# Rescheduled next-tile steps, pair transposes moved to another PSUM bank, and layer-1 and last-layer sums kept in PSUM

A Trainium2 kernel in raw Bass, reviewed for correctness before it was run.

## The reference

~~~python
import numpy as np
import jax
import jax.numpy as jnp
def _softmax(x, axis=-1):
    return jax.nn.softmax(x, axis=axis)
def _gelu(x):
    return jax.nn.gelu(x, approximate=True)
def _silu(x):
    return jax.nn.silu(x)
def _sigmoid(x):
    return jax.nn.sigmoid(x)
def _layernorm(x, axis=-1, eps=1e-05):
    m = jnp.mean(x, axis=axis, keepdims=True)
    v = jnp.var(x, axis=axis, keepdims=True)
    return (x - m) / jnp.sqrt(v + eps)
def _scatter_add(tgt, idx, src, axis=0):
    return tgt.at[idx].add(src)
def _segment_sum(src, seg, n):
    return jax.ops.segment_sum(src, seg, n)
kernel_name = 'mk_rec_standalone_d1_rec_r8_6c65bb'
def setup_inputs(seed: int=0):
    np.random.seed(seed)
    _w = jnp.asarray
    def _rec_inputs():
        import jax
        import jax.numpy as jnp
        _rk = jax.random.key(seed)
        r_dense_x = -0.00338568 + 1.0005 * jax.random.normal(jax.random.fold_in(_rk, 1), (512, 13), jnp.float32)
        r_cat_idx = jnp.stack([jax.random.randint(jax.random.fold_in(jax.random.fold_in(_rk, 2), 0), (512,), 2, 12500, jnp.int32), jax.random.randint(jax.random.fold_in(jax.random.fold_in(_rk, 2), 1), (512,), 1, 99999, jnp.int32), jax.random.randint(jax.random.fold_in(jax.random.fold_in(_rk, 2), 2), (512,), 0, 12500, jnp.int32), jax.random.randint(jax.random.fold_in(jax.random.fold_in(_rk, 2), 3), (512,), 5, 12500, jnp.int32), jax.random.randint(jax.random.fold_in(jax.random.fold_in(_rk, 2), 4), (512,), 20, 99993, jnp.int32), jax.random.randint(jax.random.fold_in(jax.random.fold_in(_rk, 2), 5), (512,), 0, 99993, jnp.int32), jax.random.randint(jax.random.fold_in(jax.random.fold_in(_rk, 2), 6), (512,), 2, 99999, jnp.int32), jax.random.randint(jax.random.fold_in(jax.random.fold_in(_rk, 2), 7), (512,), 2, 99995, jnp.int32), jax.random.randint(jax.random.fold_in(jax.random.fold_in(_rk, 2), 8), (512,), 0, 99999, jnp.int32), jax.random.randint(jax.random.fold_in(jax.random.fold_in(_rk, 2), 9), (512,), 2, 99986, jnp.int32), jax.random.randint(jax.random.fold_in(jax.random.fold_in(_rk, 2), 10), (512,), 4, 99999, jnp.int32), jax.random.randint(jax.random.fold_in(jax.random.fold_in(_rk, 2), 11), (512,), 15, 99999, jnp.int32), jax.random.randint(jax.random.fold_in(jax.random.fold_in(_rk, 2), 12), (512,), 0, 99989, jnp.int32), jax.random.randint(jax.random.fold_in(jax.random.fold_in(_rk, 2), 13), (512,), 5, 99990, jnp.int32), jax.random.randint(jax.random.fold_in(jax.random.fold_in(_rk, 2), 14), (512,), 2, 99996, jnp.int32), jax.random.randint(jax.random.fold_in(jax.random.fold_in(_rk, 2), 15), (512,), 3, 99994, jnp.int32), jax.random.randint(jax.random.fold_in(jax.random.fold_in(_rk, 2), 16), (512,), 0, 99998, jnp.int32), jax.random.randint(jax.random.fold_in(jax.random.fold_in(_rk, 2), 17), (512,), 13, 99998, jnp.int32), jax.random.randint(jax.random.fold_in(jax.random.fold_in(_rk, 2), 18), (512,), 10, 12498, jnp.int32), jax.random.randint(jax.random.fold_in(jax.random.fold_in(_rk, 2), 19), (512,), 0, 99999, jnp.int32), jax.random.randint(jax.random.fold_in(jax.random.fold_in(_rk, 2), 20), (512,), 0, 99995, jnp.int32), jax.random.randint(jax.random.fold_in(jax.random.fold_in(_rk, 2), 21), (512,), 1, 99998, jnp.int32), jax.random.randint(jax.random.fold_in(jax.random.fold_in(_rk, 2), 22), (512,), 1, 99997, jnp.int32), jax.random.randint(jax.random.fold_in(jax.random.fold_in(_rk, 2), 23), (512,), 2, 99989, jnp.int32), jax.random.randint(jax.random.fold_in(jax.random.fold_in(_rk, 2), 24), (512,), 6, 12500, jnp.int32), jax.random.randint(jax.random.fold_in(jax.random.fold_in(_rk, 2), 25), (512,), 2, 99995, jnp.int32)], axis=1)
        return (r_dense_x, r_cat_idx)
    r_dense_x, r_cat_idx = _rec_inputs()
    def _L0_rec_setup():
        import jax, jax.numpy as jnp
        import numpy as np
        N_CAT, N_CONT, E, VOCAB = (26, 13, 128, 12500)
        B = 2048
        DENSE_DIMS = [512, 256]
        TOP_DIMS = [1024, 1024, 512, 256]
        N_PAIRS = (N_CAT + 1) * N_CAT // 2
        TOP_IN = N_PAIRS + E
        def _dense_params(key, dims):
            Ws, bs, ks = ([], [], jax.random.split(key, len(dims) - 1))
            for i, k in enumerate(ks):
                fan_in, fan_out = (dims[i], dims[i + 1])
                Ws.append(jax.random.normal(k, (fan_in, fan_out), jnp.float32) / np.sqrt(fan_in).astype(np.float32))
                bs.append(jnp.zeros((fan_out,), jnp.float32))
            return (Ws, bs)
        key = jax.random.key(seed)
        k_x, k_i, k_e, k_b, k_t = jax.random.split(key, 5)
        dense_x = jax.random.normal(k_x, (B, N_CONT), jnp.float32)
        cat_idx = jax.random.randint(k_i, (B, N_CAT), 0, VOCAB, jnp.int64)
        emb_table = jax.random.normal(k_e, (N_CAT, VOCAB, E), jnp.float32) * 0.01
        (Wd1, Wd2, Wdf), (bd1, bd2, bdf) = _dense_params(k_b, [N_CONT] + DENSE_DIMS + [E])
        (Wt1, Wt2, Wt3, Wt4, Wo), (bt1, bt2, bt3, bt4, bo) = _dense_params(k_t, [TOP_IN] + TOP_DIMS + [1])
        return dict(dense_x=dense_x, cat_idx=cat_idx, emb_table=emb_table, Wd1=Wd1, bd1=bd1, Wd2=Wd2, bd2=bd2, Wdf=Wdf, bdf=bdf, Wt1=Wt1, bt1=bt1, Wt2=Wt2, bt2=bt2, Wt3=Wt3, bt3=bt3, Wt4=Wt4, bt4=bt4, Wo=Wo, bo=bo)
    _L0_rec_all = _L0_rec_setup()
    _L0_rec_in = {k: v for k, v in _L0_rec_all.items() if k in ('emb_table', 'Wd1', 'bd1', 'Wd2', 'bd2', 'Wdf', 'bdf', 'Wt1', 'bt1', 'Wt2', 'bt2', 'Wt3', 'bt3', 'Wt4', 'bt4', 'Wo', 'bo')}
    del _L0_rec_all
    return {'r_dense_x': r_dense_x, 'r_cat_idx': r_cat_idx, 'L0_rec_emb_table': _L0_rec_in['emb_table'], 'L0_rec_Wd1': _L0_rec_in['Wd1'], 'L0_rec_bd1': _L0_rec_in['bd1'], 'L0_rec_Wd2': _L0_rec_in['Wd2'], 'L0_rec_bd2': _L0_rec_in['bd2'], 'L0_rec_Wdf': _L0_rec_in['Wdf'], 'L0_rec_bdf': _L0_rec_in['bdf'], 'L0_rec_Wt1': _L0_rec_in['Wt1'], 'L0_rec_bt1': _L0_rec_in['bt1'], 'L0_rec_Wt2': _L0_rec_in['Wt2'], 'L0_rec_bt2': _L0_rec_in['bt2'], 'L0_rec_Wt3': _L0_rec_in['Wt3'], 'L0_rec_bt3': _L0_rec_in['bt3'], 'L0_rec_Wt4': _L0_rec_in['Wt4'], 'L0_rec_bt4': _L0_rec_in['bt4'], 'L0_rec_Wo': _L0_rec_in['Wo'], 'L0_rec_bo': _L0_rec_in['bo']}
def reference(r_dense_x, r_cat_idx, L0_rec_emb_table, L0_rec_Wd1, L0_rec_bd1, L0_rec_Wd2, L0_rec_bd2, L0_rec_Wdf, L0_rec_bdf, L0_rec_Wt1, L0_rec_bt1, L0_rec_Wt2, L0_rec_bt2, L0_rec_Wt3, L0_rec_bt3, L0_rec_Wt4, L0_rec_bt4, L0_rec_Wo, L0_rec_bo):
    import jax
    import jax.numpy as jnp
    def _L0_rec_ref(dense_x, cat_idx, emb_table, Wd1, bd1, Wd2, bd2, Wdf, bdf, Wt1, bt1, Wt2, bt2, Wt3, bt3, Wt4, bt4, Wo, bo):
        import jax, jax.numpy as jnp
        import numpy as np
        N_CAT, N_CONT, E, VOCAB = (26, 13, 128, 12500)
        B = 2048
        DENSE_DIMS = [512, 256]
        TOP_DIMS = [1024, 1024, 512, 256]
        N_PAIRS = (N_CAT + 1) * N_CAT // 2
        TOP_IN = N_PAIRS + E
        def _dense_params(key, dims):
            Ws, bs, ks = ([], [], jax.random.split(key, len(dims) - 1))
            for i, k in enumerate(ks):
                fan_in, fan_out = (dims[i], dims[i + 1])
                Ws.append(jax.random.normal(k, (fan_in, fan_out), jnp.float32) / np.sqrt(fan_in).astype(np.float32))
                bs.append(jnp.zeros((fan_out,), jnp.float32))
            return (Ws, bs)
        fm = emb_table[jnp.arange(N_CAT)[None, :], cat_idx]
        h = jax.nn.relu(dense_x @ Wd1 + bd1)
        h = jax.nn.relu(h @ Wd2 + bd2)
        dense = jax.nn.relu(h @ Wdf + bdf)
        Z = jnp.concatenate([fm, dense[:, None, :]], axis=1)
        S = jnp.einsum('bie,bje->bij', Z, Z)
        iu, ju = np.triu_indices(N_CAT + 1, k=1)
        interactions = S[:, iu, ju]
        x = jnp.concatenate([interactions, dense], axis=-1)
        x = jax.nn.relu(x @ Wt1 + bt1)
        x = jax.nn.relu(x @ Wt2 + bt2)
        x = jax.nn.relu(x @ Wt3 + bt3)
        x = jax.nn.relu(x @ Wt4 + bt4)
        return jax.nn.sigmoid(x @ Wo + bo)
    y = _L0_rec_ref(r_dense_x, r_cat_idx, L0_rec_emb_table, L0_rec_Wd1, L0_rec_bd1, L0_rec_Wd2, L0_rec_bd2, L0_rec_Wdf, L0_rec_bdf, L0_rec_Wt1, L0_rec_bt1, L0_rec_Wt2, L0_rec_bt2, L0_rec_Wt3, L0_rec_bt3, L0_rec_Wt4, L0_rec_bt4, L0_rec_Wo, L0_rec_bo)
    return y
_drawn_inputs = setup_inputs
def setup_inputs(seed=0):
    import zlib
    import numpy as np
    out = dict(_drawn_inputs(seed))
    spreads = {'L0_rec_bd1': (0.0, 0.8),
     'L0_rec_bd2': (0.0, 0.8),
     'L0_rec_bdf': (0.0, 0.8),
     'L0_rec_bt1': (0.0, 0.731),
     'L0_rec_bt2': (0.0, 0.285),
     'L0_rec_bt3': (0.0, 0.524),
     'L0_rec_bt4': (0.0, 0.8)}
    factors = {'r_dense_x': 4.758,
     'L0_rec_emb_table': 8.0,
     'L0_rec_Wd1': 5.207,
     'L0_rec_Wd2': 5.439,
     'L0_rec_Wdf': 3.865,
     'L0_rec_Wt1': 4.142,
     'L0_rec_Wt2': 2.74,
     'L0_rec_Wt3': 4.233,
     'L0_rec_Wt4': 3.12,
     'L0_rec_Wo': 4.006}
    for name, (base, spread) in spreads.items():
        noise = np.random.default_rng([zlib.crc32(name.encode()), seed]).standard_normal(out[name].shape)
        drawn = base * np.exp(spread * noise) if base else spread * noise
        out[name] = jnp.asarray(drawn.astype(out[name].dtype))
    for name, factor in factors.items():
        out[name] = (out[name] * factor).astype(out[name].dtype)
    return out
~~~

## The kernel before

This version passed the check below.

~~~python
import concourse.bass as bass
from concourse import mybir
from contextlib import ExitStack
F32 = mybir.dt.float32
F32R = mybir.dt.float32r
I32 = mybir.dt.int32
U32 = mybir.dt.uint32
ALU = mybir.AluOpType
ACT = mybir.ActivationFunctionType
P = 128
N_CAT, N_CONT, E, VOCAB = 26, 13, 128, 12500
BATCH = 512
TILES = BATCH // P
BOT = [N_CONT, 512, 256, E]
NZ = N_CAT + 1
HALF = NZ // 2
PAIRS = NZ * HALF
PAIR_CHUNKS = 3
IC = NZ // PAIR_CHUNKS
PC = IC * HALF
TOP = [PAIRS + E, 1024, 1024, 512, 256]
M1, M2, M3 = (n // P for n in TOP[1:4])
HALF2 = TOP[2] // 2
Q = 4
GROUPS = P // Q
HALF_G = GROUPS // 2
GATHERS = TILES * N_CAT
BLOCK = 13
ZG = 4
Z_BANKS = [(n, min(ZG, N_CAT - n)) for n in range(0, N_CAT, ZG)]
NB = len(Z_BANKS)
SAMPLES = [(n + k) * P // N_CAT for n, k in Z_BANKS]
READY = [0] + [m // Q for m in SAMPLES]
RING = 40
PRODUCTS_2, PRODUCTS_3 = 6 * M1, 3 * M2
AT_2, AT_3 = M1, M1 + PRODUCTS_2
STEPS = {
    2: [("t", 0)], 5: [("g", 0)], 6: [("t", 1)], AT_2 + 4: [("g", 1)], AT_2 + 10: [("t", 2)], AT_2 + 18: [("g", 2)],
    AT_2 + 27: [("t", 3)], AT_2 + 36: [("g", 3)], AT_2 + 42: [("t", 4)], AT_3 + 2: [("g", 4)], AT_3 + 5: [("t", 5)],
    AT_3 + 10: [("t", 6)], AT_3 + 13: [("g", 5)], AT_3 + 15: [("g", 6)],
}
TURN_3, LAYER_4 = 0, 3
TURN_2 = (PRODUCTS_2 // 2 + 6, 6)
SPLIT_3 = (10, 20, 34, 44)
SPLITS = M1 + M2 // 2
COLS = {}
_at = 0
for _name, _n in (("bd1", 4), ("bd2", 2), ("bdf", 1), ("bt1", M1), ("bo", 1)):
    COLS[_name] = _at
    _at += _n
N_SMALL = _at
ROW2, ROW3, ROW4, ROWO = 0, TOP[2], TOP[2] + TOP[3], TOP[2] + TOP[3] + TOP[4]
N_ROWS = ROWO + TOP[4]
def at_least(engine, sem, n):
    if n > 0:
        engine.wait_ge(sem, n)
def build(nc, x_t, cat_idx, emb, small, rows_in, wd1, wd2, wdf, wt1, wt2, wt3, wt4, out):
    ctx = ExitStack()
    with ctx:
        def sb(name, shape, dt=F32, where=ctx):
            return where.enter_context(nc.sbuf_tensor(name, shape, dt))
        def pb(name, shape, dt=F32):
            return ctx.enter_context(nc.psum_tensor(name, shape, dt))
        def sem(name):
            return ctx.enter_context(nc.semaphore(name))
        w1 = sb("w1", [P, PAIR_CHUNKS, TOP[1]])
        w2h = sb("w2h", [P, M1, TOP[2]], F32R)
        w3h = sb("w3h", [P, M2, TOP[3]], F32R)
        with ExitStack() as whole:
            w2 = sb("w2", [P, M1, TOP[2]], where=whole)
            w3 = sb("w3", [P, M2, TOP[3]], where=whole)
        w2l = sb("w2l", [P, M1, TOP[2]], F32R)
        w3l = sb("w3l", [P, M2, TOP[3]], F32R)
        w4 = sb("w4", [P, M3, TOP[4]])
        sm = sb("sm", [P, N_SMALL])
        bc = sb("bc", [P, N_ROWS])
        rows = sb("rows", [P, RING, E])
        zt = sb("zt", [P, GROUPS, Q, 32])
        raw = sb("raw", [P, 2, HALF2])
        xt = sb("xt", [P, PAIR_CHUNKS, P])
        dense_t = sb("dense_t", [P, BATCH])
        pre = sb("pre", [P, TILES, M1, P])
        ident = sb("ident", [P, P])
        row_of = sb("row_of", [P, GATHERS], I32)
        act = sb("act", [P, 2, HALF2])
        a3 = sb("a3", [P, M3, P])
        z4 = sb("z4", [P, 2, TOP[4]])
        logits = sb("logits", [P, TILES])
        probs = sb("probs", [TILES, P])
        table_warm = sb("table_warm", [P, 1])
        with ExitStack() as start:
            xb = sb("xb", [P, NZ + HALF, 32], where=start)
            with ExitStack() as first:
                wdf_sb = sb("wdf_sb", [P, 2, BOT[3]], where=first)
                idx = sb("idx", [P, GATHERS], I32, where=first)
                idx_clip = sb("idx_clip", [P, GATHERS], I32, where=first)
                idx_neg = sb("idx_neg", [P, GATHERS], I32, where=first)
                place = sb("place", [P, BLOCK], I32, where=first)
                of_26 = sb("of_26", [P, 2, BLOCK], I32, where=first)
                base = sb("base", [P, 2, BLOCK], I32, where=first)
            xp = sb("xp", [P, NZ, HALF], where=start)
            sb("gap", [P, 2 * M1 * P - 32 * (NZ + HALF) - PAIRS], where=start)
            w1d = sb("w1d", [P, TOP[1]], where=start)
            wd2_sb = sb("wd2_sb", [P, 4, BOT[2]], where=start)
        a1h = sb("a1h", [P, M1, P], F32R)
        a1l = sb("a1l", [P, M1, P], F32R)
        a2h = sb("a2h", [P, M2, P], F32R)
        a2l = sb("a2l", [P, M2, P], F32R)
        xc = act[:, 0, :][0:N_CONT, :]
        wd1_sb = a3[:].rearrange("p a b -> p (a b)")[0:N_CONT, :]
        flat_pre = pre[:].rearrange("p t m b -> p (t m b)")
        h1 = flat_pre[:, 0:4 * BATCH].rearrange("p (m b) -> p m b", m=4)
        h2 = flat_pre[:, 4 * BATCH:6 * BATCH].rearrange("p (m b) -> p m b", m=2)
        tp = pb("tp", [P, 2, 512])
        ft = pb("ft", [P, 2, 512])
        gp = pb("gp", [P, 2, 512])
        mp = pb("mp", [P, 2, 512])
        idx_in = sem("idx_in")
        bottom_in = sem("bottom_in")
        small_in = sem("small_in")
        wd2_in = sem("wd2_in")
        w1d_in = sem("w1d_in")
        w1_in = [sem(f"w1_in{c}") for c in range(PAIR_CHUNKS)]
        w4_in = sem("w4_in")
        rows_sem = sem("rows_sem")
        w_in = [sem(f"w_in{n}") for n in range(SPLITS)]
        place_made = sem("place_made")
        base_step = sem("base_step")
        ident_made = sem("ident_made")
        zeroed = sem("zeroed")
        idx_step = sem("idx_step")
        gathered = [[sem(f"gathered{p}_{b}") for b in range(NB)] for p in range(2)]
        bot_ready = sem("bot_ready")
        bot_out = sem("bot_out")
        pre_ready = sem("pre_ready")
        pre_out = sem("pre_out")
        w_hi = sem("w_hi")
        w_lo = sem("w_lo")
        ft_ready = sem("ft_ready")
        zt_act = sem("zt_act")
        zt_dve = sem("zt_dve")
        zt_dense = sem("zt_dense")
        gram_ready = sem("gram_ready")
        xb_ready = sem("xb_ready")
        xp_act = sem("xp_act")
        xp_dve = sem("xp_dve")
        pairs_ready = sem("pairs_ready")
        xt_ready = sem("xt_ready")
        l1_ready = sem("l1_ready")
        l1_out = sem("l1_out")
        a1_hi = sem("a1_hi")
        a1_lo = sem("a1_lo")
        l2_ready = sem("l2_ready")
        a2_hi = sem("a2_hi")
        a2_lo = sem("a2_lo")
        l3_ready = sem("l3_ready")
        raw_ready = sem("raw_ready")
        turned = sem("turned")
        a3_ready = sem("a3_ready")
        l4_ready = sem("l4_ready")
        z4_ready = sem("z4_ready")
        logits_ready = sem("logits_ready")
        probs_ready = sem("probs_ready")
        row_ready = sem("row_ready")
        out_done = sem("out_done")
        def bias(name, m):
            return sm[:, COLS[name] + m:COLS[name] + m + 1]
        def sums(n):
            return gp[:, :, 0:HALF_G * NZ].rearrange("p r (k j) -> p j r k", k=HALF_G)[:, 0:n, :, :]
        def pairs_of(i0, n):
            flat = xb[:].rearrange("p a b -> p (a b)")
            return bass.AP(tensor=flat.tensor, offset=flat.offset + 33 * i0 + 32, ap=[list(flat.ap[0]), [33, n], [32, HALF]])
        def bank_pieces(n):
            b = n % NB
            at, end = Z_BANKS[b][0] * P, (Z_BANKS[b][0] + Z_BANKS[b][1]) * P
            first, last = -(-at // N_CAT), end // N_CAT
            samples = zt[:].rearrange("p g q f -> p (g q) f")
            bank = ft[:, n % 2, :]
            pieces = [(samples[:, first:last, 0:N_CAT], bank[:, first * N_CAT - at:last * N_CAT - at].rearrange("p (s f) -> p s f", f=N_CAT))]
            if at % N_CAT:
                pieces.append((samples[:, first - 1, at % N_CAT:N_CAT], bank[:, 0:N_CAT - at % N_CAT]))
            if end % N_CAT:
                pieces.append((samples[:, last, 0:end % N_CAT], bank[:, last * N_CAT - at:end - at]))
            return pieces
        def steps(t, place):
            return STEPS.get(place, ()) if t < TILES - 1 else ()
        def pairs_bank(t):
            return ft[0:PC, NB * (t + 1) % 2, 0:PAIR_CHUNKS * P]
        def split_weights(n):
            if n < M1:
                return [w[:, n, :] for w in (w2, w2h, w2l)]
            k = 2 * (n - M1)
            return [w[:, k:k + 2, :].rearrange("p k n -> p (k n)") for w in (w3, w3h, w3l)]
        block = ctx.enter_context(nc.Block())
        @block.sync
        def _(sp):
            sp.dma_start(idx[:], cat_idx).then_inc(idx_in, 16)
            sp.dma_start(wd1_sb[:], wd1).then_inc(bottom_in, 16)
            sp.dma_start(xc[:], x_t).then_inc(bottom_in, 16)
            sp.dma_start(sm[:], small).then_inc(small_in, 16)
            sp.dma_start(wd2_sb[:], wd2.rearrange("(k p) n -> p k n", p=P)).then_inc(wd2_in, 16)
            sp.wait_ge(idx_step, 4)
            sp.dma_start(wdf_sb[:], wdf.rearrange("(k p) n -> p k n", p=P)).then_inc(wd2_in, 16)
            def load_to_split(n):
                dst = split_weights(n)[0]
                if n < M1:
                    src = wt2[n * P:(n + 1) * P, :]
                else:
                    k = 2 * (n - M1)
                    src = wt3[k * P:(k + 2) * P, :].rearrange("(k p) n -> p k n", p=P)
                    dst = dst.rearrange("p (k n) -> p k n", k=2)
                sp.dma_start(dst, src).then_inc(w_in[n], 16)
            load_to_split(0)
            sp.dma_start(w1d[:], wt1[PAIRS:PAIRS + E, :]).then_inc(w1d_in, 16)
            for n in range(1, M1):
                if n >= 3:
                    sp.wait_ge(w_in[n - 2], 16)
                load_to_split(n)
            for c in range(PAIR_CHUNKS):
                if c < 2:
                    sp.wait_ge(w_in[M1 - 2 + c], 16)
                else:
                    sp.wait_ge(w1_in[0], 16)
                sp.dma_start(w1[0:PC, c, :], wt1[c * PC:(c + 1) * PC, :]).then_inc(w1_in[c], 16)
            sp.wait_ge(gathered[0][NB - 1], 16 * Z_BANKS[NB - 1][1])
            sp.dma_start(bc[:], bass.AP(tensor=rows_in.tensor, offset=rows_in.offset, ap=[[0, P], [1, N_ROWS]])).then_inc(rows_sem, 16)
            for n in range(M1, SPLITS):
                if n >= M1 + 1:
                    at_least(sp, rows_sem if n == M1 + 1 else w_in[n - 2], 16)
                load_to_split(n)
            sp.dma_start(w4[:], wt4.rearrange("(k p) n -> p k n", p=P)).then_inc(w4_in, 16)
            sp.wait_ge(probs_ready, 1)
            sp.dma_start(out.rearrange("(t p) o -> t (p o)", p=P), probs[:]).then_inc(out_done, 16)
            sp.wait_ge(out_done, 16)
        @block.gpsimd
        def _(pool):
            pool.iota(place[:], pattern=[[P, BLOCK]], base=0, channel_multiplier=1).then_inc(place_made, 1)
            pool.memset(ident[:], 0.0).then_inc(ident_made, 1)
            pool.wait_ge(ident_made, 1)
            pool.affine_select(out=ident[:], in_=ident[:], compare_op=ALU.not_equal, fill=1.0, base=0,
                               pattern=[[-1, P]], channel_multiplier=1).then_inc(ident_made, 1)
            pool.wait_ge(idx_step, 4)
            for n in range(GATHERS):
                t, f = divmod(n, N_CAT)
                if n >= RING:
                    before, was = divmod(n - RING, N_CAT)
                    pool.wait_ge(ft_ready, NB * before + was // ZG + 1)
                pool.indirect_dma_start(
                    out=rows[:, n % RING, :], out_offset=None, in_=emb.rearrange("c v e -> (c v) e"),
                    in_offset=bass.IndirectOffsetOnAxis(ap=row_of[:, n:n + 1].bitcast(U32), axis=0),
                ).then_inc(gathered[t % 2][f // ZG], 16)
        @block.tensor
        def _(pe):
            def bottom():
                pe.wait_ge(bottom_in, 32)
                n = 0
                for m in range(4):
                    at_least(pe, bot_out, n - 1)
                    pe.matmul(mp[:, n % 2, :], wd1_sb[:, m * P:(m + 1) * P], xc[:], start=True, stop=True).then_inc(bot_ready, 1)
                    n += 1
                pe.wait_ge(wd2_in, 32)
                for m in range(2):
                    at_least(pe, bot_out, n - 1)
                    for k in range(4):
                        if m == 0:
                            pe.wait_ge(bot_out, k + 1)
                        last = pe.matmul(mp[:, n % 2, :], wd2_sb[:, k, m * P:(m + 1) * P], h1[:, k, :], start=(k == 0), stop=(k == 3))
                    last.then_inc(bot_ready, 1)
                    n += 1
                for k in range(2):
                    pe.wait_ge(bot_out, 4 + k + 1)
                    last = pe.matmul(mp[:, n % 2, :], wdf_sb[:, k, :], h2[:, k, :], start=(k == 0), stop=(k == 1))
                last.then_inc(bot_ready, 1)
            def dense_products(m):
                if m == 0:
                    pe.wait_ge(bot_out, 7)
                elif m >= 2:
                    pe.wait_ge(pre_out, m - 1)
                pe.matmul(mp[:, (m + 1) % 2, :], w1d[:, m * P:(m + 1) * P], dense_t[:], start=True, stop=True).then_inc(pre_ready, 1)
            def transpose_bank(t, b):
                n = NB * t + b
                first, count = Z_BANKS[b]
                pe.wait_ge(gathered[t % 2][b], 16 * count * (t // 2 + 1))
                at_least(pe, zt_dve if n % 2 else zt_act, n // 2)
                for k in range(count):
                    last = pe.transpose(ft[:, n % 2, k * P:(k + 1) * P], rows[:, (N_CAT * t + first + k) % RING, :], ident[:])
                last.then_inc(ft_ready, 1)
            def grams(t, b):
                n = NB * t + b
                if b == 0:
                    pe.wait_ge(zt_dense, t + 1)
                    at_least(pe, xb_ready, 2 * t)
                pe.wait_ge(zt_dve if n % 2 else zt_act, n // 2 + 1)
                if b > 0:
                    pe.wait_ge(zt_act if n % 2 else zt_dve, (n - 1) // 2 + 1)
                for g in range(READY[b], READY[b + 1]):
                    r, k = divmod(g, HALF_G)
                    for q in range(Q):
                        last = pe.matmul(gp[32 * q:32 * (q + 1), r, NZ * k:NZ * (k + 1)], zt[:, g, q, :], zt[:, g, q, 0:NZ],
                                         start=True, stop=True)
                if b == NB - 1:
                    last.then_inc(gram_ready, 1)
            def next_tile(t, place):
                for step, b in steps(t, place):
                    if step == "t":
                        transpose_bank(t + 1, b)
                    else:
                        grams(t + 1, b)
            def transpose_pairs(t):
                for c in range(PAIR_CHUNKS):
                    if c == 0:
                        pe.wait_ge(xp_act, t + 1)
                    if c == 1:
                        pe.wait_ge(xp_dve, t + 1)
                    src = xp[:, IC * c:IC * (c + 1), :].rearrange("p i d -> p (i d)")
                    last = pe.transpose(pairs_bank(t)[:, c * P:(c + 1) * P], src, ident[:])
                last.then_inc(pairs_ready, 1)
            def layer_1(t):
                for m in range(M1):
                    next_tile(t, m)
                    if m == 0:
                        pe.wait_ge(xt_ready, t + 1)
                    for k in range(PAIR_CHUNKS):
                        last = pe.matmul(tp[:, m // 4, (m % 4) * P:(m % 4 + 1) * P], w1[0:PC, k, m * P:(m + 1) * P], xt[0:PC, k, :],
                                         start=(k == 0), stop=(k == PAIR_CHUNKS - 1))
                    if m % 4 == 3:
                        last.then_inc(l1_ready, 1)
                    if t > 0 and m == TURN_3:
                        turn(t - 1, 2)
                    if t > 0 and m == LAYER_4:
                        layer_4(t - 1)
            def turn(t, h):
                pe.wait_ge(raw_ready, 3 * t + h + 1)
                for c in range(4):
                    last = pe.transpose(tp[:, min(h, 1), c * P:(c + 1) * P], raw[:, h % 2, c * P:(c + 1) * P], ident[:])
                last.then_inc(turned, 1)
            def layer_2(t):
                if t == 0:
                    pe.wait_ge(w_lo, M1)
                for n in range(PRODUCTS_2):
                    next_tile(t, AT_2 + n)
                    if n == TURN_2[0]:
                        turn(t, 0)
                    if n == PRODUCTS_2 // 2:
                        at_least(pe, z4_ready, t)
                    h, k, part = n // (3 * M1), n % (3 * M1) // 3, n % 3
                    cols = slice(h * HALF2, (h + 1) * HALF2)
                    if h == 0 and k % 4 == 0 and part == 0:
                        pe.wait_ge(a1_hi, 2 * t + k // 4 + 1)
                    if h == 0 and k % 4 == 0 and part == 2:
                        pe.wait_ge(a1_lo, 2 * t + k // 4 + 1)
                    a, w = ((a1h, w2h), (a1h, w2l), (a1l, w2h))[part]
                    last = pe.matmul(mp[:, h, :], a[:, k, :], w[:, k, cols], start=(k == 0 and part == 0), stop=(k == M1 - 1 and part == 2))
                    if k == M1 - 1 and part == 2:
                        last.then_inc(l2_ready, 1)
            def layer_3(t):
                for n in range(PRODUCTS_3):
                    next_tile(t, AT_3 + n)
                    if n == TURN_2[1]:
                        turn(t, 1)
                    k, part = n // 3, n % 3
                    if t == 0 and k % 2 == 0 and part == 0:
                        pe.wait_ge(w_lo, M1 + k // 2 + 1)
                    if k % 4 == 0 and part == 0:
                        pe.wait_ge(a2_hi, 2 * t + k // 4 + 1)
                    if k % 4 == 0 and part == 2:
                        pe.wait_ge(a2_lo, 2 * t + k // 4 + 1)
                    a, w = ((a2h, w3h), (a2h, w3l), (a2l, w3h))[part]
                    last = pe.matmul(mp[:, 0, :], a[:, k, :], w[:, k, :], start=(n == 0), stop=(n == PRODUCTS_3 - 1))
                last.then_inc(l3_ready, 1)
            def layer_4(t):
                if t == 0:
                    pe.wait_ge(w4_in, 16)
                for k in range(M3):
                    if t < TILES - 1 and k == 0:
                        pe.wait_ge(a3_ready, t + 1)
                    if t == TILES - 1 and k % 2 == 0:
                        pe.wait_ge(a3_ready, t + 1 + k // 2)
                    last = pe.matmul(mp[:, 1, 0:TOP[4]], a3[:, k, :], w4[:, k, :], start=(k == 0), stop=(k == M3 - 1))
                last.then_inc(l4_ready, 1)
            def keep_busy(n):
                pe.wait_ge(w_hi, 1)
                for _ in range(n):
                    pe.matmul(tp[:, 0, :], w2h[:, 0, 0:P], w2h[:, 0, 0:HALF2], start=True, stop=True)
            bottom()
            pe.wait_ge(ident_made, 2)
            transpose_bank(0, 0)
            transpose_bank(0, 1)
            pe.wait_ge(w1d_in, 16)
            dense_products(0)
            dense_products(1)
            transpose_bank(0, 2)
            pe.wait_ge(zeroed, 1)
            grams(0, 0)
            grams(0, 1)
            dense_products(2)
            dense_products(3)
            transpose_bank(0, 3)
            grams(0, 2)
            dense_products(4)
            dense_products(5)
            transpose_bank(0, 4)
            grams(0, 3)
            dense_products(6)
            transpose_bank(0, 5)
            grams(0, 4)
            dense_products(7)
            keep_busy(3)
            grams(0, 5)
            transpose_bank(0, 6)
            grams(0, 6)
            keep_busy(6)
            transpose_pairs(0)
            keep_busy(2)
            for c in range(PAIR_CHUNKS):
                pe.wait_ge(w1_in[c], 16)
            pe.wait_ge(pre_out, M1)
            for t in range(TILES):
                layer_1(t)
                layer_2(t)
                layer_3(t)
                if t < TILES - 1:
                    transpose_pairs(t + 1)
            t = TILES - 1
            for h in range(2):
                pe.wait_ge(raw_ready, 3 * t + 2 + h + 1)
                for c in range(2):
                    last = pe.transpose(tp[:, h, c * P:(c + 1) * P], raw[:, 0, (2 * h + c) * P:(2 * h + c + 1) * P], ident[:])
                last.then_inc(turned, 1)
            layer_4(t)
            pe.wait_ge(logits_ready, TILES)
            pe.transpose(gp[0:TILES, 0, 0:P], logits[:], ident[:]).then_inc(row_ready, 1)
        @block.scalar
        def _(sc):
            def split_hi(n):
                weights, high, _ = split_weights(n)
                sc.wait_ge(w_in[n], 16)
                sc.copy(high, weights).then_inc(w_hi, 1)
            def bottom_out(n):
                name, m, dst = (("bd1", n, h1[:, n, :]) if n < 4 else ("bd2", n - 4, h2[:, n - 4, :]) if n < 6 else ("bdf", 0, dense_t[:]))
                sc.wait_ge(bot_ready, n + 1)
                sc.activation(dst, mp[:, n % 2, :], ACT.Relu, bias=bias(name, m)).then_inc(bot_out, 1)
            def dense_products_out(m):
                sc.wait_ge(pre_ready, m + 1)
                sc.activation(pre[:, :, m, :], mp[:, (m + 1) % 2, :].rearrange("p (t b) -> p t b", t=TILES), ACT.Identity,
                              bias=bias("bt1", m)).then_inc(pre_out, 1)
            def features(t, b):
                n = NB * t + b
                if n % 2 == 0:
                    sc.wait_ge(ft_ready, n + 1)
                    for dst, src in bank_pieces(n):
                        last = sc.copy(dst, src)
                    last.then_inc(zt_act, 1)
                if b == 0:
                    sc.wait_ge(ft_ready, n + 1)
                    if t == 0:
                        sc.wait_ge(bot_out, 7)
                    sc.copy(zt[:, :, :, N_CAT].rearrange("p g q -> p q g"),
                            dense_t[:, t * P:(t + 1) * P].rearrange("p (q g) -> p q g", q=Q)).then_inc(zt_dense, 1)
            def next_tile(t, place):
                for step, b in steps(t, place):
                    if step == "t":
                        features(t + 1, b)
            def pairs_out(t):
                sc.wait_ge(xb_ready, 2 * t + 1)
                sc.copy(xp[:, 0:NZ - HALF, :], pairs_of(0, NZ - HALF)).then_inc(xp_act, 1)
                sc.wait_ge(pairs_ready, t + 1)
                sc.copy(xt[0:PC, :, :].rearrange("p c b -> p (c b)"), pairs_bank(t)).then_inc(xt_ready, 1)
            def layer_1_hi(t, h):
                sc.wait_ge(l1_out, 2 * t + h + 1)
                sc.activation(a1h[:, 4 * h:4 * h + 4, :].rearrange("p m b -> p (m b)"), act[:, h, :], ACT.Relu).then_inc(a1_hi, 1)
            def layer_2_hi(t, h):
                sc.wait_ge(turned, 3 * t + h + 1)
                sc.activation(a2h[:, 4 * h:4 * h + 4, :].rearrange("p m b -> p (m b)"), tp[:, h, :], ACT.Relu).then_inc(a2_hi, 1)
            def relu_3(t):
                sc.wait_ge(turned, 3 * t + 3)
                sc.activation(a3[:].rearrange("p m b -> p (m b)"), tp[:, 1, :], ACT.Relu).then_inc(a3_ready, 1)
            sc.wait_ge(ident_made, 2)
            sc.activation(table_warm[:], ident[:, 0:1], ACT.Sigmoid)
            sc.wait_ge(small_in, 16)
            for n in range(4):
                bottom_out(n)
            split_hi(0)
            split_hi(1)
            bottom_out(4)
            split_hi(2)
            split_hi(3)
            bottom_out(5)
            split_hi(4)
            bottom_out(6)
            features(0, 0)
            dense_products_out(0)
            dense_products_out(1)
            features(0, 2)
            split_hi(5)
            dense_products_out(2)
            dense_products_out(3)
            split_hi(6)
            dense_products_out(4)
            dense_products_out(5)
            split_hi(7)
            features(0, 4)
            dense_products_out(6)
            dense_products_out(7)
            features(0, 6)
            pairs_out(0)
            for t in range(TILES):
                for m in range(M1):
                    next_tile(t, m)
                    if t > 0 and m == TURN_3:
                        relu_3(t - 1)
                    if m == M1 - 2:
                        layer_1_hi(t, 0)
                layer_1_hi(t, 1)
                for n in range(PRODUCTS_2):
                    next_tile(t, AT_2 + n)
                    if t == 0 and n in SPLIT_3:
                        split_hi(M1 + SPLIT_3.index(n))
                    if n == TURN_2[0]:
                        layer_2_hi(t, 0)
                for n in range(PRODUCTS_3):
                    next_tile(t, AT_3 + n)
                    if n == TURN_2[1]:
                        layer_2_hi(t, 1)
                if t < TILES - 1:
                    pairs_out(t + 1)
            t = TILES - 1
            for h in range(2):
                sc.wait_ge(turned, 3 * t + 2 + h + 1)
                sc.activation(a3[:, 2 * h:2 * h + 2, :].rearrange("p m b -> p (m b)"), tp[:, h, 0:2 * P], ACT.Relu).then_inc(a3_ready, 1)
            sc.wait_ge(row_ready, 1)
            sc.activation(probs[:], gp[0:TILES, 0, 0:P], ACT.Sigmoid, bias=bias("bo", 0)[0:TILES, :]).then_inc(probs_ready, 1)
        @block.vector
        def _(ve):
            ve.wait_ge(place_made, 1)
            ve.tensor_scalar(of_26[:, 0, :], place[:], 2521.0, None, ALU.mult).then_inc(base_step, 1)
            ve.wait_ge(base_step, 1)
            ve.tensor_scalar(of_26[:, 1, :], of_26[:, 0, :], 16, None, ALU.logical_shift_right).then_inc(base_step, 1)
            ve.wait_ge(base_step, 2)
            ve.scalar_tensor_tensor(out=base[:, 0, :], in0=of_26[:, 1, :], scalar=float(-N_CAT), in1=place[:], op0=ALU.mult,
                                    op1=ALU.add).then_inc(base_step, 1)
            ve.wait_ge(base_step, 3)
            ve.tensor_scalar(base[:, 1, :], base[:, 0, :], float(VOCAB), None, ALU.mult).then_inc(base_step, 1)
            ve.wait_ge(idx_in, 16)
            ve.tensor_scalar(idx_clip[:], idx[:], float(-VOCAB), float(VOCAB - 1), ALU.max, ALU.min).then_inc(idx_step, 1)
            ve.wait_ge(idx_step, 1)
            ve.tensor_scalar(idx_neg[:], idx_clip[:], 0.0, float(VOCAB), ALU.is_lt, ALU.mult).then_inc(idx_step, 1)
            ve.wait_ge(idx_step, 2)
            ve.tensor_tensor(idx[:], idx_clip[:], idx_neg[:], ALU.add).then_inc(idx_step, 1)
            ve.wait_ge(idx_step, 3)
            ve.wait_ge(base_step, 4)
            ve.tensor_tensor(row_of[:].rearrange("p (k c) -> p k c", c=BLOCK), idx[:].rearrange("p (k c) -> p k c", c=BLOCK),
                             base[:, 1:2, :].to_broadcast([P, GATHERS // BLOCK, BLOCK]), ALU.add).then_inc(idx_step, 1)
            ve.memset(zt[:, :, :, NZ:32], 0.0).then_inc(zeroed, 1)
            def split_lo(n):
                weights, high, low = split_weights(n)
                ve.wait_ge(w_hi, n + 1)
                ve.tensor_tensor(low, weights, high.bitcast(F32), ALU.subtract).then_inc(w_lo, 1)
            def features(t, b):
                n = NB * t + b
                if n % 2:
                    ve.wait_ge(ft_ready, n + 1)
                    for dst, src in bank_pieces(n):
                        last = ve.tensor_copy(dst, src)
                    last.then_inc(zt_dve, 1)
            def next_tile(t, place):
                for step, b in steps(t, place):
                    if step == "t":
                        features(t + 1, b)
            def turn_sums(t):
                ve.wait_ge(gram_ready, t + 1)
                for x, n in ((xb[:, 0:NZ, :], NZ), (xb[:, NZ:NZ + HALF, :], HALF)):
                    ve.transpose(x, sums(n)).then_inc(xb_ready, 1)
                ve.wait_ge(xb_ready, 2 * (t + 1))
                ve.tensor_copy(xp[:, NZ - HALF:NZ, :], pairs_of(NZ - HALF, HALF)).then_inc(xp_dve, 1)
            def layer_1_sum(t, h):
                ve.wait_ge(l1_ready, 2 * t + h + 1)
                ve.tensor_tensor(act[:, h, :], tp[:, h, :], pre[:, t, 4 * h:4 * h + 4, :].rearrange("p m b -> p (m b)"), ALU.add).then_inc(l1_out, 1)
            def layer_1_lo(t, h):
                ve.wait_ge(a1_hi, 2 * t + h + 1)
                ve.scalar_tensor_tensor(out=a1l[:, 4 * h:4 * h + 4, :].rearrange("p m b -> p (m b)"), in0=act[:, h, :], scalar=0.0,
                                        in1=a1h[:, 4 * h:4 * h + 4, :].rearrange("p m b -> p (m b)").bitcast(F32),
                                        op0=ALU.max, op1=ALU.subtract).then_inc(a1_lo, 1)
            def layer_2_sum(t, h):
                ve.wait_ge(l2_ready, 2 * t + h + 1)
                ve.tensor_tensor(raw[:, h, :], mp[:, h, :], bc[:, ROW2 + h * HALF2:ROW2 + (h + 1) * HALF2], ALU.add).then_inc(raw_ready, 1)
            def layer_2_lo(t, h):
                ve.wait_ge(a2_hi, 2 * t + h + 1)
                ve.scalar_tensor_tensor(out=a2l[:, 4 * h:4 * h + 4, :].rearrange("p m b -> p (m b)"), in0=tp[:, h, :], scalar=0.0,
                                        in1=a2h[:, 4 * h:4 * h + 4, :].rearrange("p m b -> p (m b)").bitcast(F32),
                                        op0=ALU.max, op1=ALU.subtract).then_inc(a2_lo, 1)
            def layer_3_sum(t):
                ve.wait_ge(l3_ready, t + 1)
                ve.tensor_tensor(raw[:, 0, :], mp[:, 0, :], bc[:, ROW3:ROW3 + TOP[3]], ALU.add).then_inc(raw_ready, 1)
            def last_layers(t):
                ve.wait_ge(l4_ready, t + 1)
                ve.tensor_tensor(z4[:, 0, :], mp[:, 1, 0:TOP[4]], bc[:, ROW4:ROW4 + TOP[4]], ALU.add).then_inc(z4_ready, 1)
                ve.wait_ge(z4_ready, t + 1)
                ve.scalar_tensor_tensor(out=z4[:, 1, :], in0=z4[:, 0, :], scalar=0.0, in1=bc[:, ROWO:ROWO + TOP[4]], op0=ALU.max,
                                        op1=ALU.mult, accum_out=logits[:, t:t + 1]).then_inc(logits_ready, 1)
            for n in range(5):
                split_lo(n)
            features(0, 1)
            split_lo(5)
            features(0, 3)
            split_lo(6)
            split_lo(7)
            features(0, 5)
            turn_sums(0)
            for t in range(TILES):
                for m in range(M1):
                    next_tile(t, m)
                    if m == M1 // 2 - 1:
                        layer_1_sum(t, 0)
                    if m == M1 - 2:
                        layer_1_lo(t, 0)
                layer_1_sum(t, 1)
                layer_1_lo(t, 1)
                if t == 0:
                    ve.wait_ge(rows_sem, 16)
                if t > 0:
                    last_layers(t - 1)
                for n in range(PRODUCTS_2):
                    if n == PRODUCTS_2 // 2:
                        layer_2_sum(t, 0)
                    next_tile(t, AT_2 + n)
                    if t == 0 and n - 2 in SPLIT_3:
                        split_lo(M1 + SPLIT_3.index(n - 2))
                    if n == TURN_2[0]:
                        layer_2_lo(t, 0)
                layer_2_sum(t, 1)
                for n in range(PRODUCTS_3):
                    next_tile(t, AT_3 + n)
                    if n == TURN_2[1]:
                        layer_2_lo(t, 1)
                if t < TILES - 1:
                    turn_sums(t + 1)
                    layer_3_sum(t)
            t = TILES - 1
            ve.wait_ge(l3_ready, t + 1)
            for h in range(2):
                ve.tensor_tensor(raw[:, 0, 2 * h * P:2 * (h + 1) * P], mp[:, 0, 2 * h * P:2 * (h + 1) * P],
                                 bc[:, ROW3 + 2 * h * P:ROW3 + 2 * (h + 1) * P], ALU.add).then_inc(raw_ready, 1)
            last_layers(t)
def pair_rows():
    rows = []
    for i in range(NZ):
        for d in range(1, HALF + 1):
            lo, hi = sorted((i, (i + d) % NZ))
            rows.append(lo * (2 * NZ - lo - 1) // 2 + hi - lo - 1)
    return rows
def kernel(**inputs):
    import numpy as np
    import concourse.bacc as bacc
    from concourse.bass_utils import run_bass_kernel_spmd as run
    a = {k.replace("L0_rec_", ""): np.asarray(v) for k, v in inputs.items()}
    small = np.concatenate([np.broadcast_to(a[n], (P, 1)) if n == "bo" else a[n].reshape(-1, P).T for n in COLS], axis=1)
    order = pair_rows() + list(range(PAIRS, PAIRS + E))
    flat = a["r_cat_idx"].reshape(TILES, Q, GROUPS, N_CAT).transpose(0, 2, 1, 3).reshape(GATHERS, P)
    laid_out = {
        "x_t": a["r_dense_x"].T, "cat_idx": flat.T, "emb": a["emb_table"], "small": small,
        "rows": np.concatenate([a[n].reshape(1, -1) for n in ("bt2", "bt3", "bt4", "Wo")], axis=1), "wd1": a["Wd1"], "wd2": a["Wd2"], "wdf": a["Wdf"],
        "wt1": a["Wt1"][order], "wt2": a["Wt2"], "wt3": a["Wt3"], "wt4": a["Wt4"],
    }
    nc = bacc.Bacc("TRN2", target_bir_lowering=False, num_devices=1, dynamic_dma_scratch_size=8192)
    arrays, args = {}, []
    for name, x in laid_out.items():
        x = np.ascontiguousarray(x)
        arrays[f"in_{name}"] = x
        args.append(nc.dram_tensor(f"in_{name}", x.shape, mybir.dt.from_np(x.dtype), kind="ExternalInput").ap())
    args.append(nc.dram_tensor("out_0", (BATCH, 1), F32, kind="ExternalOutput").ap())
    build(nc, *args)
    r = run(nc, [arrays], core_ids=[0])
    return r.results[0]["out_0"]
~~~

## The change

The change fills the tensor engine's stream better by coalescing the next tile's Gram products into three larger groups, starting its first transpose earlier, and running the pair transposes inside layer 3. To free the `ft` banks for that, the pair transposes now land in `mp` bank 1. The layer-1 sum and the layer-4 bias add are done in place in PSUM, which removes the `act` buffer and half of `z4`. The low-part weight split is cut into quarter-row pieces.

~~~diff
--- before.py
+++ after.py
@@ -34,16 +34,18 @@
 RING = 40
 PRODUCTS_2, PRODUCTS_3 = 6 * M1, 3 * M2
 AT_2, AT_3 = M1, M1 + PRODUCTS_2
 STEPS = {
-    2: [("t", 0)], 5: [("g", 0)], 6: [("t", 1)], AT_2 + 4: [("g", 1)], AT_2 + 10: [("t", 2)], AT_2 + 18: [("g", 2)],
-    AT_2 + 27: [("t", 3)], AT_2 + 36: [("g", 3)], AT_2 + 42: [("t", 4)], AT_3 + 2: [("g", 4)], AT_3 + 5: [("t", 5)],
-    AT_3 + 10: [("t", 6)], AT_3 + 13: [("g", 5)], AT_3 + 15: [("g", 6)],
+    6: [("t", 1, 1)], AT_2 + 4: [("g", 0, 1)], AT_2 + 10: [("t", 2, 2)], AT_2 + 27: [("t", 3, 3)],
+    AT_2 + 36: [("g", 2, 3)], AT_2 + 40: [("t", 4, 4)], AT_3 + 1: [("t", 5, 5)], AT_3 + 7: [("t", 6, 6)],
+    AT_3 + 11: [("g", 4, 6)], AT_3 + 22: [("p", 0, 0)],
 }
+FIRST_STEP = (2, 0, 0)
 TURN_3, LAYER_4 = 0, 3
 TURN_2 = (PRODUCTS_2 // 2 + 6, 6)
 SPLIT_3 = (10, 20, 34, 44)
 SPLITS = M1 + M2 // 2
+PIECE = TOP[2] // 4
 COLS = {}
 _at = 0
 for _name, _n in (("bd1", 4), ("bd2", 2), ("bdf", 1), ("bt1", M1), ("bo", 1)):
     COLS[_name] = _at
@@ -81,11 +83,10 @@
         dense_t = sb("dense_t", [P, BATCH])
         pre = sb("pre", [P, TILES, M1, P])
         ident = sb("ident", [P, P])
         row_of = sb("row_of", [P, GATHERS], I32)
-        act = sb("act", [P, 2, HALF2])
         a3 = sb("a3", [P, M3, P])
-        z4 = sb("z4", [P, 2, TOP[4]])
+        z4 = sb("z4", [P, TOP[4]])
         logits = sb("logits", [P, TILES])
         probs = sb("probs", [TILES, P])
         table_warm = sb("table_warm", [P, 1])
         with ExitStack() as start:
@@ -105,9 +106,9 @@
         a1h = sb("a1h", [P, M1, P], F32R)
         a1l = sb("a1l", [P, M1, P], F32R)
         a2h = sb("a2h", [P, M2, P], F32R)
         a2l = sb("a2l", [P, M2, P], F32R)
-        xc = act[:, 0, :][0:N_CONT, :]
+        xc = raw[:, 0, :][0:N_CONT, :]
         wd1_sb = a3[:].rearrange("p a b -> p (a b)")[0:N_CONT, :]
         flat_pre = pre[:].rearrange("p t m b -> p (t m b)")
         h1 = flat_pre[:, 0:4 * BATCH].rearrange("p (m b) -> p m b", m=4)
         h2 = flat_pre[:, 4 * BATCH:6 * BATCH].rearrange("p (m b) -> p m b", m=2)
@@ -182,11 +183,13 @@
             if end % N_CAT:
                 pieces.append((samples[:, last, 0:end % N_CAT], bank[:, last * N_CAT - at:end - at]))
             return pieces
         def steps(t, place):
-            return STEPS.get(place, ()) if t < TILES - 1 else ()
-        def pairs_bank(t):
-            return ft[0:PC, NB * (t + 1) % 2, 0:PAIR_CHUNKS * P]
+            if t == TILES - 1:
+                return ()
+            return [("t", 0, 0)] if place == FIRST_STEP[t] else STEPS.get(place, ())
+        def pairs_bank():
+            return mp[0:PC, 1, 0:PAIR_CHUNKS * P]
         def split_weights(n):
             if n < M1:
                 return [w[:, n, :] for w in (w2, w2h, w2l)]
             k = 2 * (n - M1)
@@ -284,37 +287,39 @@
                 at_least(pe, zt_dve if n % 2 else zt_act, n // 2)
                 for k in range(count):
                     last = pe.transpose(ft[:, n % 2, k * P:(k + 1) * P], rows[:, (N_CAT * t + first + k) % RING, :], ident[:])
                 last.then_inc(ft_ready, 1)
-            def grams(t, b):
+            def grams(t, a, b):
                 n = NB * t + b
-                if b == 0:
+                if a == 0:
                     pe.wait_ge(zt_dense, t + 1)
                     at_least(pe, xb_ready, 2 * t)
                 pe.wait_ge(zt_dve if n % 2 else zt_act, n // 2 + 1)
                 if b > 0:
                     pe.wait_ge(zt_act if n % 2 else zt_dve, (n - 1) // 2 + 1)
-                for g in range(READY[b], READY[b + 1]):
+                for g in range(READY[a], READY[b + 1]):
                     r, k = divmod(g, HALF_G)
                     for q in range(Q):
                         last = pe.matmul(gp[32 * q:32 * (q + 1), r, NZ * k:NZ * (k + 1)], zt[:, g, q, :], zt[:, g, q, 0:NZ],
                                          start=True, stop=True)
                 if b == NB - 1:
                     last.then_inc(gram_ready, 1)
             def next_tile(t, place):
-                for step, b in steps(t, place):
+                for step, a, b in steps(t, place):
                     if step == "t":
                         transpose_bank(t + 1, b)
+                    elif step == "g":
+                        grams(t + 1, a, b)
                     else:
-                        grams(t + 1, b)
+                        transpose_pairs(t + 1)
             def transpose_pairs(t):
                 for c in range(PAIR_CHUNKS):
                     if c == 0:
                         pe.wait_ge(xp_act, t + 1)
                     if c == 1:
                         pe.wait_ge(xp_dve, t + 1)
                     src = xp[:, IC * c:IC * (c + 1), :].rearrange("p i d -> p (i d)")
-                    last = pe.transpose(pairs_bank(t)[:, c * P:(c + 1) * P], src, ident[:])
+                    last = pe.transpose(pairs_bank()[:, c * P:(c + 1) * P], src, ident[:])
                 last.then_inc(pairs_ready, 1)
             def layer_1(t):
                 for m in range(M1):
                     next_tile(t, m)
@@ -390,26 +395,26 @@
             dense_products(0)
             dense_products(1)
             transpose_bank(0, 2)
             pe.wait_ge(zeroed, 1)
-            grams(0, 0)
-            grams(0, 1)
+            grams(0, 0, 0)
+            grams(0, 1, 1)
             dense_products(2)
             dense_products(3)
             transpose_bank(0, 3)
-            grams(0, 2)
+            grams(0, 2, 2)
             dense_products(4)
             dense_products(5)
             transpose_bank(0, 4)
-            grams(0, 3)
+            grams(0, 3, 3)
             dense_products(6)
             transpose_bank(0, 5)
-            grams(0, 4)
+            grams(0, 4, 4)
             dense_products(7)
             keep_busy(3)
-            grams(0, 5)
+            grams(0, 5, 5)
             transpose_bank(0, 6)
-            grams(0, 6)
+            grams(0, 6, 6)
             keep_busy(6)
             transpose_pairs(0)
             keep_busy(2)
             for c in range(PAIR_CHUNKS):
@@ -418,10 +423,8 @@
             for t in range(TILES):
                 layer_1(t)
                 layer_2(t)
                 layer_3(t)
-                if t < TILES - 1:
-                    transpose_pairs(t + 1)
             t = TILES - 1
             for h in range(2):
                 pe.wait_ge(raw_ready, 3 * t + 2 + h + 1)
                 for c in range(2):
@@ -457,19 +460,19 @@
                         sc.wait_ge(bot_out, 7)
                     sc.copy(zt[:, :, :, N_CAT].rearrange("p g q -> p q g"),
                             dense_t[:, t * P:(t + 1) * P].rearrange("p (q g) -> p q g", q=Q)).then_inc(zt_dense, 1)
             def next_tile(t, place):
-                for step, b in steps(t, place):
+                for step, _, b in steps(t, place):
                     if step == "t":
                         features(t + 1, b)
             def pairs_out(t):
                 sc.wait_ge(xb_ready, 2 * t + 1)
                 sc.copy(xp[:, 0:NZ - HALF, :], pairs_of(0, NZ - HALF)).then_inc(xp_act, 1)
                 sc.wait_ge(pairs_ready, t + 1)
-                sc.copy(xt[0:PC, :, :].rearrange("p c b -> p (c b)"), pairs_bank(t)).then_inc(xt_ready, 1)
+                sc.copy(xt[0:PC, :, :].rearrange("p c b -> p (c b)"), pairs_bank()).then_inc(xt_ready, 1)
             def layer_1_hi(t, h):
                 sc.wait_ge(l1_out, 2 * t + h + 1)
-                sc.activation(a1h[:, 4 * h:4 * h + 4, :].rearrange("p m b -> p (m b)"), act[:, h, :], ACT.Relu).then_inc(a1_hi, 1)
+                sc.activation(a1h[:, 4 * h:4 * h + 4, :].rearrange("p m b -> p (m b)"), tp[:, h, :], ACT.Relu).then_inc(a1_hi, 1)
             def layer_2_hi(t, h):
                 sc.wait_ge(turned, 3 * t + h + 1)
                 sc.activation(a2h[:, 4 * h:4 * h + 4, :].rearrange("p m b -> p (m b)"), tp[:, h, :], ACT.Relu).then_inc(a2_hi, 1)
             def relu_3(t):
@@ -554,18 +557,21 @@
             ve.memset(zt[:, :, :, NZ:32], 0.0).then_inc(zeroed, 1)
             def split_lo(n):
                 weights, high, low = split_weights(n)
                 ve.wait_ge(w_hi, n + 1)
-                ve.tensor_tensor(low, weights, high.bitcast(F32), ALU.subtract).then_inc(w_lo, 1)
+                for c in range(0, TOP[2], PIECE):
+                    cols = slice(c, c + PIECE)
+                    last = ve.tensor_tensor(low[:, cols], weights[:, cols], high[:, cols].bitcast(F32), ALU.subtract)
+                last.then_inc(w_lo, 1)
             def features(t, b):
                 n = NB * t + b
                 if n % 2:
                     ve.wait_ge(ft_ready, n + 1)
                     for dst, src in bank_pieces(n):
                         last = ve.tensor_copy(dst, src)
                     last.then_inc(zt_dve, 1)
             def next_tile(t, place):
-                for step, b in steps(t, place):
+                for step, _, b in steps(t, place):
                     if step == "t":
                         features(t + 1, b)
             def turn_sums(t):
                 ve.wait_ge(gram_ready, t + 1)
@@ -574,12 +580,12 @@
                 ve.wait_ge(xb_ready, 2 * (t + 1))
                 ve.tensor_copy(xp[:, NZ - HALF:NZ, :], pairs_of(NZ - HALF, HALF)).then_inc(xp_dve, 1)
             def layer_1_sum(t, h):
                 ve.wait_ge(l1_ready, 2 * t + h + 1)
-                ve.tensor_tensor(act[:, h, :], tp[:, h, :], pre[:, t, 4 * h:4 * h + 4, :].rearrange("p m b -> p (m b)"), ALU.add).then_inc(l1_out, 1)
+                ve.tensor_tensor(tp[:, h, :], tp[:, h, :], pre[:, t, 4 * h:4 * h + 4, :].rearrange("p m b -> p (m b)"), ALU.add).then_inc(l1_out, 1)
             def layer_1_lo(t, h):
                 ve.wait_ge(a1_hi, 2 * t + h + 1)
-                ve.scalar_tensor_tensor(out=a1l[:, 4 * h:4 * h + 4, :].rearrange("p m b -> p (m b)"), in0=act[:, h, :], scalar=0.0,
+                ve.scalar_tensor_tensor(out=a1l[:, 4 * h:4 * h + 4, :].rearrange("p m b -> p (m b)"), in0=tp[:, h, :], scalar=0.0,
                                         in1=a1h[:, 4 * h:4 * h + 4, :].rearrange("p m b -> p (m b)").bitcast(F32),
                                         op0=ALU.max, op1=ALU.subtract).then_inc(a1_lo, 1)
             def layer_2_sum(t, h):
                 ve.wait_ge(l2_ready, 2 * t + h + 1)
@@ -593,11 +599,11 @@
                 ve.wait_ge(l3_ready, t + 1)
                 ve.tensor_tensor(raw[:, 0, :], mp[:, 0, :], bc[:, ROW3:ROW3 + TOP[3]], ALU.add).then_inc(raw_ready, 1)
             def last_layers(t):
                 ve.wait_ge(l4_ready, t + 1)
-                ve.tensor_tensor(z4[:, 0, :], mp[:, 1, 0:TOP[4]], bc[:, ROW4:ROW4 + TOP[4]], ALU.add).then_inc(z4_ready, 1)
+                ve.tensor_tensor(mp[:, 1, 0:TOP[4]], mp[:, 1, 0:TOP[4]], bc[:, ROW4:ROW4 + TOP[4]], ALU.add).then_inc(z4_ready, 1)
                 ve.wait_ge(z4_ready, t + 1)
-                ve.scalar_tensor_tensor(out=z4[:, 1, :], in0=z4[:, 0, :], scalar=0.0, in1=bc[:, ROWO:ROWO + TOP[4]], op0=ALU.max,
+                ve.scalar_tensor_tensor(out=z4[:], in0=mp[:, 1, 0:TOP[4]], scalar=0.0, in1=bc[:, ROWO:ROWO + TOP[4]], op0=ALU.max,
                                         op1=ALU.mult, accum_out=logits[:, t:t + 1]).then_inc(logits_ready, 1)
             for n in range(5):
                 split_lo(n)
             features(0, 1)
~~~

## The check

The check is the build for the chip, then a run in the instruction-level simulator with its race detector on. The run must end, and the outputs must be finite and agree with the reference within bounds. The ways it can end:

A. it passes
B. a data race: two accesses to the same memory (SBUF, PSUM or DRAM) that nothing orders, a PSUM bank conflict among them
C. a semaphore race: a wait that different increments can meet, or an increment or clear that is not ordered with a wait and can change what the wait sees
D. deadlock or hang: instructions wait on each other for ever, whether the build finds the cycle, the simulator stops, or the run times out
E. NaN or inf turns up in an output or on the way
F. wrong values: finite, but they differ from the reference by more than the check allows
G. a read of memory that was never written or still holds another tile's data, or an access out of bounds
H. the build refuses the kernel: no space, an operand or instruction that the hardware rules do not allow, or a check of the builder such as low-precision accumulation
I. the chip stops the program with an error

## The review, before the run

**`mp` bank 1 across tiles: the highest risk.** `layer_4(t-1)` writes `mp[:, 1, 0:256]` during `layer_1(t)`. `last_layers(t-1)` then runs two VectorE instructions on it.
- The first is now an in-place add and increments `z4_ready`.
- The second is `scalar_tensor_tensor(out=z4[:], in0=mp[:, 1, 0:TOP[4]], ...)`. It reads the bank again and increments only `logits_ready`.

PE overwrites that bank at product 24 of `layer_2(t)`, `pe.matmul(mp[:, h, :], ...)` with h = 1 and `start=True`. Its guard is the unchanged `at_least(pe, z4_ready, t)`. That value is reached when the add completes, before the second instruction has read anything. In the old version the add was the last reader of `mp`, so the guard was sufficient. Now it covers one reader too few.

Other paths that could order the pair, taking t = 1:
- `a1_lo` at 2t+2 comes from an instruction placed before `last_layers(t-1)` in VectorE's stream, and `a1_hi` at 2t+2 from a ScalarE activation that waits for `l1_out` 2t+2, which VectorE also raises before `last_layers(t-1)`.
- `grams(2, 0, 1)` at place 12 waits `zt_dve` 8. Bank 15 satisfies that, and VectorE copies it at place 6 of layer 1, also before.
- The transpose at place 18 is bank 16 and waits `gathered[0][2]` and `zt_act`, neither raised by VectorE.
- At t = 2 VectorE copies bank 23 after `last_layers(1)`, but PE first waits for `zt_dve` 12 at product 36.
- `raw_ready` 3t+1 is first awaited by `turn(t, 0)` at product 30.
- `logits_ready` is awaited only after all tiles.

Nothing orders the read before the write for t = 1, 2, 3. About ten products separate them in practice, so values would probably survive. A detector that follows semaphore order still sees an unordered read and write of one PSUM bank.

**Pair transposes in `mp` bank 1: safe.** At layer-3 product 22, `turn(t, 1)` has already waited for `raw_ready` 3t+2, so `layer_2_sum(t, 1)` has finished reading. ACT's copy-out is covered by `xt_ready`, which PE awaits before `layer_4`. Layer 3 accumulates in bank 0, a separate zero region. For tile 0, `xp_act` follows `dense_products_out(7)` in ACT order.

**No deadlock at product 22.** `xp_act` and `xp_dve` need `turn_sums(t+1)`, which needs `gram_ready` t+2. PE issues that at product 11, and every earlier ACT and VectorE step depends on PE products up to 7.

**`tp` in place: safe.** ACT waits `l1_out`, and VectorE's second read waits `a1_hi`. PE's next write to either bank, `turn(t, 0)` at product 30, follows `a1_lo` 2t+2, awaited at product 14. Meanwhile PE writes only the other bank.

**`ft` and `zt`: safe.** Bank n waits for the copy of bank n-2. `grams(4, 6)` waits for banks 5 and 6, and bank 4 shares bank 6's ordered counter. Ranges 0–8, 9–18 and 19–31 cover all 32 groups. `FIRST_STEP[t]` is indexed only for t = 0..2.

**SBUF reuse: safe.** `xc` in `raw[:, 0, :]` is last read by the bottom matmuls, long before `layer_2_sum(0, 0)`, which waits `l2_ready`. `xb` and `xp` overlay `a1h` and `a1l`. They are rewritten only after `gram_ready`, which follows layer 2 in PE order. Their reuse as activations follows `l1_ready`.

**`split_lo` pieces: safe.** Four 256-column pieces cover the 1024 columns, and the last carries the increment on an in-order engine. Each instruction has at most one PSUM input, and all PSUM writes are fp32. The arithmetic is unchanged.

The least trusted place is `at_least(pe, z4_ready, t)` against the second instruction of `last_layers`.

A 9%, B 85%, C 1%, D 1%, E 0.5%, F 1.5%, G 0.5%, H 1%, I 0.5%.

Forecast: B.

## The result

The version failed with a data race.

~~~text
PsumBankConflict: PSUM bank conflict (core 0): PE WRITE(mp) and the earlier DVE READ(mp) both use PSUM bank 7, partitions 0-31, and nothing orders them: the earlier instruction is DVE instruction #100 and engine PE is only synchronized with DVE instructions through #99. Two engines may not access one 2048-byte PSUM bank within the same 32-partition quadrant at the same time, reads included and whether or not their bytes overlap (here partitions 0-127 on DVE and 0-127 on PE): the bank is one single-ported RAM per partition and the hardware does not arbitrate. On trn2 the NEFF runs to completion and NRT reports TRAINIUM_NC_ERROR_TYPE_PSUM_COLLISION (NRT_EXEC_COMPLETED_WITH_ERR, code 1004), a colliding read can return corrupted data and a colliding Activation or DVE write is mostly dropped; measured for every pairing of a PE write, an Activation read or write and a DVE read or write in one block, clean across quadrants and across banks. Order the two with a semaphore wait, or put them on different banks. (neuron-cc's scheduler fences such pairs, in a pass concourse does not run; Tile serializes the accesses to each PSUM bank.)
Prior Instruction I-2112 : DVE TensorScalarPtr wait:S[z4_ready]>=1 out=[dt.float32@z4_set:[[256, 128], [1, 256]], dt.float32@logits_set:[[4, 128], [1, 1]]] in=[dt.float32@mp_set+512:[[1024, 128], [1, 256]], 0, dt.float32@bc_set+1792:[[2048, 128], [1, 256]]] op0=AluOpType.max reverse0=False op1=AluOpType.mult reverse1=False apply_transpose=False is_tensor_scalar_addr=False is_scalar_tensor_tensor=True is_tensor_tensor_scan=False negate_second_output=False  update:S[logits_ready]++1
Current Instruction I-1150 :  PE Matmult wait:S[z4_ready]>=1 out=[dt.float32@mp_set+512:[[1024, 128], [1, 512]]] in=[dt.float32r@w2h_set+512:[[8192, 128], [1, 512]], dt.float32r@a1h_set:[[1024, 128], [1, 128]]] start_tensor_calc=True stop_tensor_calc=False tile_size=(128, 128) tile_position=(0, 0) 
~~~

## The repair

A later version passed the same check. Against the failing version:

~~~diff
--- before.py
+++ after.py
@@ -347,7 +347,7 @@
                     if n == TURN_2[0]:
                         turn(t, 0)
                     if n == PRODUCTS_2 // 2:
-                        at_least(pe, z4_ready, t)
+                        at_least(pe, logits_ready, t)
                     h, k, part = n // (3 * M1), n % (3 * M1) // 3, n % 3
                     cols = slice(h * HALF2, (h + 1) * HALF2)
                     if h == 0 and k % 4 == 0 and part == 0:
~~~

## Why

**The pair in the message.** Two rewritten lines in `last_layers` and one line left unchanged in `layer_2` cause the conflict. The layer-4 bias add now writes back into `mp[:, 1, 0:TOP[4]]` and carries `.then_inc(z4_ready, 1)`. The next VectorE instruction, `ve.scalar_tensor_tensor(out=z4[:], in0=mp[:, 1, 0:TOP[4]], ...)`, reads that bank again and carries only `.then_inc(logits_ready, 1)`. On PE, the overwrite of the bank is still guarded by `at_least(pe, z4_ready, t)`.

Before the change the add wrote `z4[:, 0, :]` in SBUF, and the second instruction read it there. The add was then the last reader of the bank, so `z4_ready` meant that the bank was free. After the change it means only that the sum is ready to be read.

**Locating the trip.** The PE instruction waits for `S[z4_ready]>=1`, so t = 1. It writes `mp_set+512` from `a1h_set` and `w2h_set+512` with `start_tensor_calc=True`. That is k = 0, part 0, h = 1: product 24 of `layer_2(1)`, where `PRODUCTS_2 // 2` is 24.

The VectorE instruction waits for the same `S[z4_ready]>=1` and updates `logits_ready`, so it is the second instruction of `last_layers(0)`. The four tensors `tp`, `ft`, `gp` and `mp` take two banks each, so `mp[:, 1]` is bank 7, as reported.

**Why nothing orders them.** Both instructions are released by the same increment. In code order VectorE holds the add (increments `z4_ready`), then the multiply (increments `logits_ready`). PE's wait reaches the add and stops there. This agrees with "DVE instruction #100" against "only synchronized with DVE instructions through #99".

At t = 1 no earlier PE wait reaches further along VectorE's stream:
- `a1_lo` at 4 is raised before `last_layers(0)`.
- The `zt_dve` value of 8 comes from a copy made during layer 1.
- `raw_ready` at 4 is first awaited at product 30.

The same guard is used at t = 2 and t = 3. The run stopped at the first conflict and shows nothing about those trips.

**The repair.** It is one line: the guard becomes `at_least(pe, logits_ready, t)`. `logits_ready` rises once per tile, on the instruction that reads the layer-4 sums last, and `last_layers(t-1)` brings it to t. That instruction itself waits for the add through `z4_ready`, so the new wait covers both accesses. This supplies the missing order and is a cure.

It adds no cycle. `last_layers(t-1)` needs `l4_ready` at t, which `layer_4(t-1)` raises inside `layer_1(t)`, earlier in PE's stream. It also precedes `layer_2_sum(t, 0)` in VectorE's stream. `logits_ready` still has a single incrementing engine.

**What is unrelated.** The new `STEPS` table, the grouped `grams`, the pair transposes in `mp` bank 1, the layer-1 sums in `tp`, `xc` in `raw` and the pieces in `split_lo` are all left as they were, and the repaired version passed. The pair transposes share bank 7 but are not part of the reported pair.

**Not settled.** No run shows whether the failing version's numbers would have come out wrong, or whether the two accesses overlapped in time.

## On a chip

It can do harm on a chip: the Trainium skill's page on PSUM says that two engines on one bank and quadrant at once raise `PSUM_COLLISION`, end the run with status 1004 and give colliding readers mostly wrong data. Even without an overlap in time, the code lets the `start=True` product replace the layer-4 sums before the multiply has read them. How often the timing would meet on hardware is not shown.

## The review in hindsight

The forecast was right in letter, place and trip. The deciding step was to ask what `z4_ready` still promised once the second instruction read PSUM: "That value is reached when the add completes, before the second instruction has read anything." The review then went through other PE waits, `a1_hi`, `a1_lo`, `zt_dve` and `zt_act` before product 24 and `raw_ready` after it, and found none before that product that reaches past the add. That closed off an indirect order.

One statement went further than its support: "About ten products separate them in practice, so values would probably survive." Ten matches the distance from product 14, where PE waits for `a1_lo`, to product 24. No durations were worked out, and the run stopped before any value could be compared. PE and the multiply wait on the same increment, so if PE is already waiting when it arrives, both are released together.

The places marked safe agree with the repaired version, which changed one line and passed.

## What to carry to other kernels

When an intermediate result moves from SBUF back into the PSUM bank it came from, its consumer becomes a new reader of that bank. Search for every wait that frees the bank and check that its semaphore shows the last reader finished, not only the instruction that used to be the last. An increment that says data in a bank is ready to read does not show that another instruction has finished reading it, so by itself it does not free the bank for overwriting. On PSUM the order between two engines is needed per bank and quadrant, reads included, even where the bytes differ.
